# A change to a kernel

A Trainium2 kernel in raw Bass for eight cores. Each change is traced through the code before it is run; then its result is given, and at the end why.

## The inputs

From the reference program:

~~~python
kernel_name = 'mk_prb_d1_jaxref_1024_c22093'
def setup_inputs(seed: int = 0):
    np.random.seed(seed)
    _w = jnp.asarray
    def _L0_attn_setup():
        import jax, jax.numpy as jnp
        import numpy as np
        BSZ, T, DM, N = (8, 4096, 1024, 64)
        LN_EPS = 1e-05
        key = jax.random.key(seed)
        ks = jax.random.split(key, 7)
        return {'x': jax.random.normal(ks[0], (BSZ, T, DM), jnp.float32), 'log_A': jax.random.normal(ks[1], (DM, N), jnp.float32) * 0.01 - 4.0, 'B_param': jax.random.normal(ks[2], (DM, N), jnp.float32) * 0.01, 'C_param': jax.random.normal(ks[3], (DM, N), jnp.float32) * 0.01, 'D_param': jnp.ones((DM,), jnp.float32), 'log_dt': jax.random.normal(ks[4], (DM,), jnp.float32) * 0.01 - 4.0, 'ln_gamma': jnp.ones((DM,), jnp.float32), 'ln_beta': jnp.zeros((DM,), jnp.float32), 'W_out': jax.random.normal(ks[5], (DM, DM), jnp.float32) / np.sqrt(DM).astype(np.float32), 'b_out': jnp.zeros((DM,), jnp.float32)}
    _L0_attn_in = _L0_attn_setup()
    def _L0_ffn_setup():
        import jax, jax.numpy as jnp
        import numpy as np
        EMB = 1024
        FF = 4 * EMB
        def _ternary(w):
            scale = jnp.maximum(jnp.mean(jnp.abs(w)), 1e-08)
            w_t = jnp.clip(jnp.round(w / scale), -1.0, 1.0)
            return w + jax.lax.stop_gradient(w_t - w)
        key = jax.random.key(seed)
        kx, k1, k2, kb1, kb2 = jax.random.split(key, 5)
        x = jax.random.normal(kx, (4, 2048, EMB), dtype=jnp.float32)
        lim1 = 1.0 / np.sqrt(EMB)
        lim2 = 1.0 / np.sqrt(FF)
        W1 = jax.random.uniform(k1, (FF, EMB), jnp.float32, -lim1, lim1)
        b1 = jax.random.uniform(kb1, (FF,), jnp.float32, -lim1, lim1)
        W2 = jax.random.uniform(k2, (EMB, FF), jnp.float32, -lim2, lim2)
        b2 = jax.random.uniform(kb2, (EMB,), jnp.float32, -lim2, lim2)
        return {'x': x, 'W1': W1, 'b1': b1, 'W2': W2, 'b2': b2}
    _L0_ffn_in = _L0_ffn_setup()
    _d = {
        "L0_attn_x": _L0_attn_in["x"],
        "L0_attn_log_A": _L0_attn_in["log_A"],
        "L0_attn_B_param": _L0_attn_in["B_param"],
        "L0_attn_C_param": _L0_attn_in["C_param"],
        "L0_attn_D_param": _L0_attn_in["D_param"],
        "L0_attn_log_dt": _L0_attn_in["log_dt"],
        "L0_attn_ln_gamma": _L0_attn_in["ln_gamma"],
        "L0_attn_ln_beta": _L0_attn_in["ln_beta"],
        "L0_attn_W_out": _L0_attn_in["W_out"],
        "L0_attn_b_out": _L0_attn_in["b_out"],
        "L0_ffn_W1": _L0_ffn_in["W1"],
        "L0_ffn_b1": _L0_ffn_in["b1"],
        "L0_ffn_W2": _L0_ffn_in["W2"],
        "L0_ffn_b2": _L0_ffn_in["b2"],
    }
    _x0 = _d["L0_attn_x"]
    _d["L0_attn_x"] = jax.random.normal(jax.random.fold_in(jax.random.key(seed), 1), (8, 2048, 1024), dtype=_x0.dtype)
    del _x0
    return _d
~~~

## The kernel

This version passes the check below. Parts that the changes do not touch are left out, as marked.

~~~python
import math
import numpy as np
from contextlib import ExitStack
import concourse.bass as bass
import concourse.mybir as mybir
# ... lines 6 to 11 stand in the diff
AF = mybir.ActivationFunctionType
ALU = mybir.AluOpType
AX = mybir.AxisListType
T, D, NS, L, M, FF = 2048, 1024, 64, 128, 16, 4096
# ... lines 16 to 19 left out
NR = len(PAIRS)
# ... lines 21 to 25 left out
NB, BT, NF, NP = 4, 512, 32, 16
ONE8, MINUS8 = 56.0, 184.0
NRES = 7
# ... lines 29 to 34 left out
NMR = 2 * NKX
CW = (NKX + 1) * NMR
RWID = 3 * 512 + 3 * 128
K_ORDER = [0, 1, NU] + list(range(2, NU))
BC_ORDER = [NU] + list(range(NU))
CUTS = [slice(0, 512), slice(512, 1024)]
# ... lines 41 to 48 stand in the diff
    dif = ii[None, :] - ii[:, None]
    mask = dif >= 0
# ... lines 51 to 83 left out
def build_nc():
# ... lines 85 to 94 left out
    w2_in = din("w2", [NP, 128, 2048])
# ... lines 96 to 101 left out
    cID_in = din("cID", [128, 128])
# ... lines 103 to 105 left out
    def place(size):
        at = cur[0]
        cur[0] = at + (size + 31) // 32 * 32
        assert cur[0] <= 229344, cur[0]
        return at
    def at(name, cols, dt, offset):
        return nc.alloc_sbuf_tensor_at(name, [128, cols], dt, offset=offset)
    a_W1Q = place(32768)
    a_W2Q = place(32768)
    a_H0 = place(32768)
    a_H1 = place(32768)
    a_H2 = place(32768)
    a_XT = place(32768)
    a_R = place(8192)
    a_MB = place(4096)
    a_ID = place(256)
    w1q8 = at("w1q8", NF * 1024, FP8, a_W1Q)
    w1qu = w1q8[:, :].bitcast(U8)
    w1qw = w1q8[:, :].bitcast(U32)
    w2q8 = at("w2q8", NF * 1024, FP8, a_W2Q)
    w2qu = w2q8[:, :].bitcast(U8)
# ... lines 127 to 144 stand in the diff
    VTs = [at(f"VTs{i}", 512, BF16, a_H1 + 26624 + 1024 * i) for i in range(2)]
    Va = [at(f"Va{i}", 8 * RW, BF16, a_H1 + 28672 + 1024 * i) for i in range(2)]
    S = at("S", 8 * NR, F32, a_H1 + 30720)
    mst = at("mst", 8 * NR, F32, a_H1 + 31392)
    cQs = [at(f"cQsb{i}", NR, BF16, a_H1 + 32064 + 64 * i) for i in range(2)]
    gx = [at(f"gx{i}", 1024, F32, a_H2 + 4096 * i) for i in range(4)]
# ... lines 151 to 200 left out
    mb = [at(f"mb{i}", 2048, U8, a_MB + 2048 * i) for i in range(2)]
    mbw = [mb[i][:, :].bitcast(U32) for i in range(2)]
# ... lines 203 to 209 stand in the diff
    sd = small("sd", M)
    rstd = small("rstd", M)
    vt1 = small("vt1", M)
    y2 = small("y2", M)
    sd2 = small("sd2", M)
    rstd2 = small("rstd2", M)
    sa = small("sa", M)
    sb = small("sb", M)
    par = small("pars", NF + 24)
    b1s = par[:, 0:NF]
    gam8, bet8, D8 = (par[:, NF + 8 * i:NF + 8 * i + 8] for i in range(3))
    ab1 = small("ab1", NP)
    ab2 = small("ab2", NP)
    tot = small("tot", 4)
# ... lines 224 to 229 stand in the diff
    pQ = nc.alloc_psum_tensor("pQ", [128, 1024], F32)
    pY = nc.alloc_psum_tensor("pY", [128, 1024], F32)
    pW = nc.alloc_psum_tensor("pW", [128, 1024], F32)
# ... lines 233 to 239 stand in the diff
        return st.enter_context(nc.semaphore(name))
    def quad_banks(q):
# ... lines 242 to 247 stand in the diff
        return bass.AP(t, off, [[0, n], [1, width]])
    with st:
# ... lines 250 to 257 left out
        d_cid = sem("d_cid")
        d_we = sem("d_we")
        d_wo = [sem(f"d_wo{i}") for i in range(2)]
        d_res1 = [sem(f"d_res1_{i}") for i in range(3)]
# ... lines 262 to 268 stand in the diff
        d_out = [sem(f"d_out{i}") for i in range(4)]
        s_cst = sem("s_cst")
# ... lines 271 to 296 left out
        s_ssm = sem("s_ssm")
# ... lines 298 to 301 left out
        s_ab2 = sem("s_ab2")
        s_tot1 = sem("s_tot1")
        s_tot2 = sem("s_tot2")
        s_sc = sem("s_sc")
        s_thr2 = sem("s_thr2")
# ... lines 307 to 309 left out
        s_fold = sem("s_fold")
        s_q1 = sem("s_q1")
# ... lines 312 to 317 stand in the diff
        s_bs = sem("s_bs")
        s_as = sem("s_as")
        s_part = sem("s_part")
        with nc.Block() as blk:
            @blk.sync
            def _(sy):
# ... lines 324 to 334 left out
                def load_w1_sum(p):
                    src = w1_in.ap()[p, :, :]
                    if p < 3:
                        sy.dma_start(res1[p][:, :], src).then_inc(d_res1[p], 16)
                    elif p < NRES:
# ... lines 340 to 342 left out
                        sy.dma_start(kr[p - 3][:, :], src).then_inc(d_kr[p - 3], 16)
                    else:
# ... lines 345 to 347 left out
                        sy.dma_start(rw[sl][:, :], src).then_inc(d_rw[sl], 16)
# ... lines 349 to 355 left out
                def load_w1_again(n):
                    if n == 0:
                        sy.wait_ge(s_xn, 14)
                    elif n == 1:
                        sy.wait_ge(s_xn, 16)
                    elif n == 2:
                        sy.wait_ge(d_yw[0], 16 * 8)
                        sy.wait_ge(d_yw[1], 16 * 8)
                    elif n == 3:
                        sy.wait_ge(s_ssm, M)
                    elif n < 8:
                        sy.wait_ge(s_wout, M)
                    else:
                        sy.wait_ge(s_q1, NRES + 1)
                    sy.dma_start(g2[n % 8][:, :],
# ... lines 371 to 399 stand in the diff
                def load_xr(e):
                    i = slot_of(e)
# ... lines 402 to 439 left out
            def _(gp):
                gp.memset(wv[0][:, :], 0.0)
                gp.memset(wv[1][:, :], 0.0)
# ... lines 443 to 448 stand in the diff
                gp.wait_ge(s_zero, 1)
                gp.dma_start(wv[0][0:NV, :], cWE_in.ap()).then_inc(d_we, 16)
                gp.dma_start(wv[1][RW:RW + NV, :], cWE_in.ap()).then_inc(d_we, 16)
                gp.wait_ge(d_x[1], 16)
                for q in range(4):
                    gp.dma_start(woT[:, q * 2048:(q + 1) * 2048],
                                 wo_in.ap()[q, :, :]).then_inc(d_wo[q // 2], 16)
                def store_yw(i):
                    gp.wait_ge(s_yWev, i + 1)
                    gp.dma_start(scr_yw.ap()[i * 128:(i + 1) * 128, :],
# ... lines 459 to 464 stand in the diff
                    i = slot_of(e)
                    gp.wait_ge(s_xs, RES_ORDER.index(e) + 1)
                    gp.dma_start(xr[i][:, :], scr_yw.ap()[e * 128:(e + 1) * 128, :],
                                 accum_op=ALU.add).then_inc(d_acc[i], 16)
# ... lines 469 to 472 left out
            def _(ac):
# ... lines 474 to 485 left out
                def gm_evict(i):
                    k = BC_ORDER[i]
                    ac.wait_ge(s_bc, i + 1)
                    ps = pW if i % 2 == 0 else pY
                    ac.activation(gm[k][:, :], ps[:, :], AF.Copy, bias=0.0,
                                  scale=1.0).then_inc(s_gm, 1)
                def sqrt1(g):
                    ac.wait_ge(s_var, g + 1)
                    ac.activation(sd.ap().unsqueeze(2)[:, 2 * g:2 * g + 2, :],
                                  mv3[:, 2 * g:2 * g + 2, 1:2], AF.Sqrt,
                                  bias=cst[:, 2:3]).then_inc(s_sq1, 1)
                def sqrt2(g):
                    ac.wait_ge(s_rs, g + 1)
                    ac.activation(sd2[:, 2 * g:2 * g + 2], y2[:, 2 * g:2 * g + 2], AF.Sqrt,
                                  bias=cst[:, 2:3]).then_inc(s_sq2, 1)
                def normalise(c):
# ... lines 502 to 504 left out
                    ac.activation(xn[c % 4][:, :], gx[c % 4][:, :], AF.Identity,
                                  bias=sb[:, c:c + 1],
                                  scale=rstd[:, c:c + 1]).then_inc(s_xn, 1)
                def xT_evict(c):
# ... lines 509 to 513 left out
                    ac.activation(xT[:, c * 1024:(c + 1) * 1024], xbank[c % 2],
                                  AF.Copy, bias=0.0, scale=1.0).then_inc(s_xTev, 1)
# ... lines 516 to 544 left out
                def yW_evict(i):
# ... lines 546 to 548 left out
                    ac.activation(yws[i % 2][:, :], pO[i][:, :], AF.Copy,
                                  bias=0.0, scale=1.0).then_inc(s_yWev, 1)
                gm_evict(0)
                ac.wait_ge(s_mrg, 1)
                ac.activation(mrow[0:NMR, :], pQ[0:NMR, 512:1024], AF.Copy, bias=0.0,
                              scale=1.0).then_inc(s_mev, 1)
# ... lines 555 to 580 left out
                for c in range(2, M):
# ... lines 582 to 594 left out
                    if c % 2 == 0 and c // 2 + 2 < 8:
                        sqrt1(c // 2 + 2)
# ... lines 597 to 603 stand in the diff
                        src = pA[n % 8].rearrange("p (k t) -> p k t", k=4)
                    else:
                        dst = h[b][:, f * BT:(f + 1) * BT]
                        src = pA[n % 8]
# ... lines 608 to 628 stand in the diff
                                  scale=1.0).then_inc(s_copy, 1)
                def scale_residual(e):
                    i = slot_of(e)
                    ac.wait_ge(d_xy[i], 16 * slot_use(e))
                    ac.activation(xr[i][:, :], xr[i][:, :], AF.Identity, bias=sb[:, e:e + 1],
                                  scale=sa[:, e:e + 1]).then_inc(s_xs, 1)
# ... lines 635 to 649 left out
            def _(dv):
                dv.memset(cst[:, 0:1], 0.0)
                dv.memset(cst[:, 1:2], 1.0)
# ... lines 653 to 658 stand in the diff
                    if c < 4:
                        dv.wait_ge(d_x[c], 16)
# ... lines 661 to 668 left out
                def stats_pair(g):
                    stats(2 * g)
                    stats(2 * g + 1)
                    dv.drain()
                    aggregate(g)
                def finish_pair(g):
                    cs = slice(2 * g, 2 * g + 2)
                    dv.wait_ge(s_sq1, g + 1)
                    dv.reciprocal(rstd[:, cs], sd[:, cs])
                    dv.drain()
# ... lines 679 to 683 left out
                    dv.drain()
                    dv.tensor_tensor(y2[:, cs], vt1[:, cs], rstd[:, cs],
                                     ALU.mult).then_inc(s_rs, 1)
                    dv.tensor_scalar(sa[:, cs], rstd[:, cs], 1.0, None, ALU.add)
                def finish_pair2(g):
                    cs = slice(2 * g, 2 * g + 2)
                    dv.wait_ge(s_sq2, g + 1)
                    dv.reciprocal(rstd2[:, cs], sd2[:, cs])
                    dv.drain()
                def power(k):
                    dv.tensor_tensor(wk[k][:, :], wk[k - 1][:, :], lG[:, :],
                                     ALU.mult).then_inc(s_w, 1)
# ... lines 696 to 702 left out
                dv.drain()
                dv.tensor_tensor(wk[0][:, :], lC, lB, ALU.mult).then_inc(s_w, 1)
                dv.tensor_scalar(lG[:, :], lA[:, :], LAM0, -TSn, ALU.subtract, ALU.mult)
                dv.drain()
                power(1)
                dv.drain()
# ... lines 709 to 742 left out
                def make_V(c):
# ... lines 744 to 746 left out
                    else:
                        dv.tensor_tensor(S3[:, :, :], S3[:, :, :], q3, ALU.add).then_inc(s_S, 1)
                    dv.drain()
                    if c >= 2:
                        dv.wait_ge(s_vtr, c - 1)
                    dv.tensor_tensor(v3[c % 2][:, :, 0:NR], S3[:, :, :], m3[:, :, :],
                                     ALU.mult).then_inc(s_vm, 1)
# ... lines 754 to 764 left out
                for k in range(NKX):
                    r0 = k * (k + 1) // 2
                    inst = dv.tensor_tensor(
# ... lines 768 to 770 left out
                inst.then_inc(s_vm, 1)
# ... lines 772 to 776 left out
                dv.drain()
# ... lines 778 to 784 left out
                for c in range(2, M):
# ... lines 786 to 791 left out
                        finish_pair2(2)
                    if c % 2 == 0 and c // 2 + 2 < 8:
# ... lines 794 to 804 stand in the diff
                    cs = slice(p * 2048, (p + 1) * 2048)
                    ws = slice(p * 512, (p + 1) * 512)
                    dv.tensor_scalar(mb[p % 2][:, :], src[:, :], thr[:, o + 2:o + 3], MINUS8,
                                     ALU.is_lt, ALU.mult)
                    dv.tensor_scalar(dst8[:, cs], src[:, :], thr[:, o + 1:o + 2], ONE8,
                                     ALU.is_gt, ALU.mult)
                    dv.drain()
                    dv.tensor_tensor(dstw[:, ws], dstw[:, ws], mbw[p % 2],
                                     ALU.bitwise_or).then_inc(done, 1)
# ... lines 814 to 820 stand in the diff
                    elif p < NRES:
                        src = kr[p - 3]
                    else:
                        n = p - NRES
# ... lines 825 to 844 stand in the diff
                    return dv.tensor_tensor(dst[:, cs, :], in0[:, cs, :], in1[:, cs, :], op, saturate=False)
                bs3 = [halves_of(bs[i], 512) for i in range(3)]
                def prep(e):
                    i = slot_of(e)
                    dv.wait_ge(d_acc[i], 16 * slot_use(e))
                    dv.tensor_tensor(xr[i][:, :], xr[i][:, :], bo_bc[:, :], ALU.add)
                def a_sum_1(q):
                    dv.tensor_tensor(a_sum_at(q)[0], h_half(2 * q, 0), h_half(2 * q + 1, 1),
                                     ALU.add).then_inc(s_as, 1)
                def a_sum_2(q):
                    dv.tensor_tensor(a_sum_at(q)[1], h_half(2 * q, 0), h_half(2 * q, 1),
                                     ALU.add).then_inc(s_as, 1)
                def a_sum_3(q):
                    dv.tensor_tensor(a_sum_at(q)[2], h_half(2 * q + 1, 0), h_half(2 * q + 1, 1),
                                     ALU.add).then_inc(s_as, 1)
                def a_differences(q):
                    dv.tensor_tensor(h_half(2 * q + 1, 0), h_half(2 * q + 1, 0),
                                     h_half(2 * q, 0), ALU.subtract).then_inc(s_as, 1)
                    dv.tensor_tensor(h_half(2 * q, 1), h_half(2 * q, 1),
                                     h_half(2 * q + 1, 1), ALU.subtract).then_inc(s_as, 1)
                def quad(q):
                    i1, i2 = slot_of(2 * q), slot_of(2 * q + 1)
                    lo, hi = CUTS
                    bank = quad_banks(q)
# ... lines 869 to 872 left out
                    dv.drain()
                    dv.tensor_tensor(fold[1][:, :], bank["c"], fold[0][:, :],
                                     ALU.subtract).then_inc(s_part, 1)
# ... lines 876 to 885 left out
                    dv.drain()
                    dv.tensor_tensor(x11, x11, fold[0][:, :], ALU.subtract)
                    dv.tensor_tensor(x22, x22, fold[1][:, :], ALU.add).then_inc(s_fold, 1)
                    dv.drain()
                    dv.wait_ge(s_mm2, products_done(q, "m3"))
                    dv.tensor_tensor(x12, x12, bank["a"], ALU.add).then_inc(s_ep, 1)
                    dv.tensor_tensor(x22, x22, bank["a"], ALU.add)
                    dv.drain()
                    dv.tensor_tensor(x22, x22, bank["d"], ALU.add).then_inc(s_ep, 1)
# ... lines 895 to 898 left out
                    dv.tensor_tensor(x21, x21, bank["b"], ALU.add).then_inc(s_ep, 1)
                    dv.tensor_tensor(x11, x11, bank["b"], ALU.add)
                    dv.drain()
# ... lines 902 to 908 stand in the diff
                dv.tensor_tensor(bo_bc[:, :], bo_bc[:, :], b2_bc[:, :], ALU.add).then_inc(s_bias, 1)
                b_sum(bs3[1], w2h[:, 0, 0, :, :], w2h[:, 0, 1, :, :], ALU.add, 0,
                      1).then_inc(s_bs, 1)
                b_sum(bs3[2], w2h[:, 1, 0, :, :], w2h[:, 1, 1, :, :], ALU.add, 0,
                      1).then_inc(s_bs, 1)
                dv.drain()
                a_sum_1(0)
# ... lines 916 to 922 stand in the diff
                      0, 1).then_inc(s_bs, 1)
                for q in range(NQ):
                    quad(q)
            @blk.tensor
            def _(te):
                def bc_pair(ps, k):
                    for hf in range(2):
                        r = 2 * k + hf
                        inst = te.matmul(ps[:, hf * 512:(hf + 1) * 512],
                                         sel8[0:2 * NU, r * 128:(r + 1) * 128], mrg[0:2 * NU, :],
                                         start=True, stop=True)
                    inst.then_inc(s_bc, 1)
                def transpose_x(c):
                    te.wait_ge(s_xn, c + 1)
                    if c >= 2:
# ... lines 938 to 944 stand in the diff
                    if c >= 1:
                        te.wait_ge(s_S, c)
                    for b in range(8):
                        inst = te.matmul(pQ[:, b * NR:(b + 1) * NR],
                                         xn[c % 4][:, b * 128:(b + 1) * 128], cQs[c % 2][:, :],
                                         start=True, stop=True)
                    inst.then_inc(s_Q, 1)
                def transpose_V(c):
# ... lines 953 to 955 left out
                    for i in range(4):
                        inst = te.transpose(vbank[:, i * 128:(i + 1) * 128],
                                            Va[c % 2][:, i * 128:(i + 1) * 128], cID[:, :])
                    inst.then_inc(s_vtr, 1)
# ... lines 960 to 970 left out
                def ssm_state(c):
                    te.wait_ge(s_vt, c + 1)
                    for b in range(8):
                        inst = te.matmul(pY[:, b * 128:(b + 1) * 128],
# ... lines 975 to 977 left out
                    inst.then_inc(s_ssm, 1)
                def wout(i):
# ... lines 980 to 984 left out
                    for hf in range(2):
                        if i == 0:
                            te.wait_ge(d_wo[hf], 32)
                        for b in range(8):
                            q = hf * 4096 + b * 512
                            inst = te.matmul(pO[i][:, hf * 512:(hf + 1) * 512],
# ... lines 991 to 993 left out
                    inst.then_inc(s_wout, 1)
# ... lines 995 to 998 left out
                for hf in range(2):
                    inst = te.matmul(pW[:, hf * 512:(hf + 1) * 512],
                                     selb[0:2, hf * 128:(hf + 1) * 128], rD[0:2, :],
                                     start=True, stop=True)
                inst.then_inc(s_bc, 1)
                def moment(k):
                    te.wait_ge(s_w, k + 1)
                    inst = te.matmul(pQ[0:NMR, 512:1024], cC[:, k * NMR:(k + 1) * NMR],
                                     wk[k][:, :], start=(k == 0), stop=(k == NKX - 1))
                    if k == NKX - 1:
                        inst.then_inc(s_mrow, 1)
                def moment_columns():
                    te.wait_ge(s_mev, 1)
                    mom = pQ[:, 0:8 * NKX].rearrange("p (k h j) -> p j k h", h=2, j=4)
                    for j in range(4):
                        inst = te.matmul(mom[:, j, :, :], mrow[0:NMR, j * 128:(j + 1) * 128],
                                         cC[0:NMR, NKX * NMR:CW], start=True, stop=True)
                    inst.then_inc(s_mom, 1)
# ... lines 1017 to 1025 left out
                moment_columns()
                te.wait_ge(s_gm, 2)
# ... lines 1028 to 1034 stand in the diff
                chunk_Q(0)
                te.wait_ge(s_gm, NU + 1)
# ... lines 1037 to 1058 left out
                te.wait_ge(s_tot1, 1)
                te.matmul(pQ[:, 0:1], onesf[:, :], tot[:, 0:1],
# ... lines 1061 to 1067 stand in the diff
                        te.wait_ge(s_vt, M)
                    if n == 2:
                        te.wait_ge(s_yTev, M)
                    if n == 4:
# ... lines 1072 to 1092 stand in the diff
                                         start=(i == 0 and not onto), stop=(i == 15),
                                         skip_group_check=onto)
                    inst.then_inc(s_mm2, 1)
                def quad(q):
                    bank = quad_banks(q)
                    t1, t2 = 2 * q, 2 * q + 1
                    n_as = 5 * q
                    a_sum = a_sum_at(q)
                    if q == 0:
                        te.wait_ge(s_gelu, 3 * NF + 28)
                    elif q == 1:
                        te.wait_ge(s_gelu, NB * NF)
# ... lines 1105 to 1119 left out
                    product(bank["a"], h_half(t1, 0), w2h[:, 0, 1, :, :], onto=True)
                    te.wait_ge(s_copy, 2 * q + 2)
                    if q == 0:
                        te.wait_ge(s_bs, 5)
                    product(bank["b"], h_half(t2, 1), w2h[:, 1, 0, :, :], onto=True)
# ... lines 1125 to 1133 stand in the diff
def kernel(**inputs):
    consts = _host_constants()
# ... lines 1136 to 1139 left out
    def cols(a):
# ... lines 1141 to 1175 left out
~~~

## The check

Each version is built for the chip and then run in the instruction-level simulator with its race detector on. The run must end, and the outputs must be finite and agree with the reference within bounds. A version can fail by a data race, a semaphore race, a deadlock, NaN or inf, wrong values, a read of memory that it has not written, or a refusal by the build. The simulator fills memory that was never written with NaN and refuses most reads of bytes that still belong to an earlier tile.

## Change 1, to the kernel above

~~~diff
--- before.py
+++ after.py
@@ -6,6 +6,8 @@
 from concourse.bass_utils import run_bass_kernel_spmd
 F32 = mybir.dt.float32
 BF16 = mybir.dt.bfloat16
+F16 = mybir.dt.float16
+I8 = mybir.dt.int8
 FP8 = mybir.dt.float8e4
 U8 = mybir.dt.uint8
 U32 = mybir.dt.uint32
@@ -41,8 +43,17 @@
 RES_ORDER = [0, 1, 2, 3] + [e for q in range(2, M // 2) for e in (2 * q + 1, 2 * q)]
 PRODUCTS = ["m1", "m5", "m2", "m6", "m3", "m4", "m7"]
 NQ = M // 2
-N_TOT2 = 74
-W2_ORDER = list(range(3, NP)) + [0, 1, 2]
+NG = NF // 2
+Q_TOT2 = 6
+GELU_ORDER = ["c22", "c11", "c21", "c12"]
+SUM_SLOT = [0, 1, 2, 3, 0, 1, 4, 5, 0, 1, 4, 5, 0, 1, 4, 5]
+W2_SLOT = [0, 1, 2, 0, 0, 3, 4, 0, 3, 4, 0, 3, 4, 0, 3, 4]
+ABS_AT_GROUP = {15 + 2 * i: i for i in range(9)}
+ABS_AT_QUAD = {0: [9, 10], 1: [11], 2: [12], 3: [13], 4: [14], 5: [15]}
+QUANT_AT_QUAD = {7: 0, 8: 1, 10: 2, 12: 3, 14: 4}
+N_IN_QUADS = len(QUANT_AT_QUAD)
+def use_of(slots, i):
+    return sum(1 for k in range(i + 1) if slots[k] == slots[i])
 def _host_constants():
     c = {}
     ii = np.arange(L, dtype=np.float64)
@@ -127,18 +138,30 @@
     w2qw = w2q8[:, :].bitcast(U32)
     h = [at("h0", NF * BT, BF16, a_H0), at("h1", NF * BT, BF16, a_H1),
          at("h2", NF * BT, BF16, a_H2), at("h3", NF * BT, BF16, a_W1Q)]
-    xT = at("xT", M * 1024, BF16, a_XT)
+    xT = at("xT", M * 1024, F16, a_XT)
     res1 = [at(f"res1_{i}", 2048, F32, a_W1Q + 8192 * (i + 1)) for i in range(3)]
     kr = [at(f"kr{i}", 2048, F32, a_W2Q + 8192 * i) for i in range(4)]
     rw = [at("rwA", 2048, F32, a_W1Q), at("rwB", 2048, F32, a_XT + 24576),
           at("rwC", 2048, F32, a_XT + 16384)]
     g2 = [at(f"g2_{i}", 2048, F32, (a_H2 if i < 4 else a_H1) + 8192 * (i % 4))
           for i in range(8)]
-    p2 = [at("p2_0", 2048, F32, a_XT), at("p2_1", 2048, F32, a_R),
-          at("p2_2", 2048, F32, a_XT + 8192)]
+    ws = [kr[0], kr[1], kr[2], kr[3], g2[6], g2[7]]
+    p2 = [at("p2_0", 2048, F32, a_XT), at("p2_1", 2048, F32, a_H2 + 24576),
+          at("p2_2", 2048, F32, a_H1 + 24576), at("p2_3", 2048, F32, a_R),
+          at("p2_4", 2048, F32, a_XT + 8192)]
+    sgq = [at(f"sgq{i}", 2048, I8, a_W2Q + 16384 + 2048 * i) for i in range(2)]
+    sgm = [at(f"sgm{i}", 2048, I8, a_MB + 2048 * i) for i in range(2)]
+    t1 = at("t1", 2048, F16, a_R)
+    t2 = at("t2", 2048, F16, a_R + 4096)
+    t4 = at("t4", 2048, F16, a_W2Q + 28672)
+    ss = [[at(f"ss{i}_{k}", 512, FP8, a_MB + 2048 * i + 512 * k) for k in range(4)]
+          for i in range(2)]
+    u2t = [at(f"u2t{i}", 512, F32, a_W2Q + 20480 + 2048 * i) for i in range(2)]
+    u3t = at("u3t", 512, F32, a_W2Q + 24576)
+    c21t = at("c21t", 512, F32, a_W2Q + 26624)
     u = [[at(f"u{i}_{k}", D, BF16, a_H0 + 10240 * i + 2048 * k) for k in range(NU + 1)]
          for i in range(2)]
-    xn = [at(f"xn{i}", D, BF16, a_H0 + 20480 + 2048 * i) for i in range(4)]
+    xn = [at(f"xn{i}", D, F16, a_H0 + 20480 + 2048 * i) for i in range(4)]
     yT = [at(f"yT{i}", D, BF16, a_H0 + 28672 + 2048 * i) for i in range(2)]
     woT = at("woT", 8 * 1024, BF16, a_H1)
     gm = [at(f"gm{k}", D, BF16, a_H1 + 16384 + 2048 * k) for k in range(NU + 1)]
@@ -203,7 +226,7 @@
     junk = at("junk", 2048, BF16, a_MB)
     cID = at("cIDb", 128, BF16, a_ID)
     def small(name, cols, dt=F32):
-        return at(name, cols, dt, place(cols * (2 if dt == BF16 else 4)))
+        return at(name, cols, dt, place(cols * (4 if dt in (F32, U32) else 2)))
     cst = small("cst", 4)
     bns = small("bns", M * 12)
     mv = small("mv", 2 * M)
@@ -224,6 +247,8 @@
     thr = small("thr", 8)
     onesf = small("onesf", 128)
     dump = small("dump", 2)
+    cID16 = small("cID16", 128, F16)
+    sgn = small("sgn", 1, U32)
     nc.const_aps.register(F32, 0.0, cst[:, 0:1])
     nc.const_aps.register(F32, 1.0, cst[:, 1:2])
     pX = nc.alloc_psum_tensor("pX", [128, 1024], F32)
@@ -233,7 +258,7 @@
     ptile = [pQ, pY, pW, pX]
     pA = [t_[:, hf * 512:(hf + 1) * 512] for t_ in ptile for hf in range(2)]
     pO = [pX if i == M - 1 else pW for i in range(M)]
-    xbank = [pX[:, 0:512].bitcast(BF16), pX[:, 512:1024].bitcast(BF16)]
+    xbank = [pX[:, 0:512].bitcast(F16), pX[:, 512:1024].bitcast(F16)]
     vbank = pQ[:, 512:1024].bitcast(BF16)
     st = ExitStack()
     def sem(name):
@@ -242,6 +267,19 @@
         t0, t1 = (pW, pX) if q % 2 == 1 else (pQ, pY)
         return {"a": t0[:, 0:512], "b": t0[:, 512:1024],
                 "c": t1[:, 0:512], "d": t1[:, 512:1024]}
+    def strassen_banks(g):
+        return {n: pA[4 * (g % 2) + i] for i, n in enumerate("abcd")}
+    def gelu_done(g, name):
+        return NF + 4 * g + GELU_ORDER.index(name) + 1
+    def sign_of(p):
+        return (sgq if p < N_IN_QUADS else sgm)[p % 2]
+    def w1_block(f, half):
+        return w1q8[:, f * 1024 + half * 512:f * 1024 + (half + 1) * 512]
+    def x_half(b, half):
+        return xT[:, b * 4096:(b + 1) * 4096].rearrange(
+            "p (c m) -> p c m", c=4)[:, :, half * 512:(half + 1) * 512]
+    def x_sum(t_):
+        return t_.ap().rearrange("p (c m) -> p c m", c=4)
     def products_done(q, name):
         return 7 * q + PRODUCTS.index(name) + 1
     def bc_row(t, off, n=128, width=D):
@@ -262,7 +300,8 @@
         d_kr = [sem(f"d_kr{i}") for i in range(4)]
         d_rw = [sem(f"d_rw{i}") for i in range(3)]
         d_g2 = [sem(f"d_g2_{i}") for i in range(8)]
-        d_p2 = [sem(f"d_p2_{i}") for i in range(3)]
+        d_ws = [sem(f"d_ws{i}") for i in range(6)]
+        d_p2 = [sem(f"d_p2_{i}") for i in range(5)]
         d_yw = [sem(f"d_yw{i}") for i in range(2)]
         d_bias = sem("d_bias")
         d_xy = [sem(f"d_xy{i}") for i in range(4)]
@@ -312,6 +351,17 @@
         s_q2 = sem("s_q2")
         s_mm1 = sem("s_mm1")
         s_gelu = sem("s_gelu")
+        s_th1 = sem("s_th1")
+        s_th = sem("s_th")
+        s_sg = sem("s_sg")
+        s_t = sem("s_t")
+        s_s12 = sem("s_s12")
+        s_s3 = sem("s_s3")
+        s_s4 = sem("s_s4")
+        s_p6, s_p7, s_p5 = sem("s_p6"), sem("s_p7"), sem("s_p5")
+        s_p2, s_p4, s_p3 = sem("s_p2"), sem("s_p4"), sem("s_p3")
+        s_u2, s_u3 = sem("s_u2"), sem("s_u3")
+        s_c22, s_c21, s_c12 = sem("s_c22"), sem("s_c21"), sem("s_c12")
         s_mm2 = sem("s_mm2")
         s_ep = sem("s_ep")
         s_bias = sem("s_bias")
@@ -371,29 +421,39 @@
                                  w1_in.ap()[NRES + n, :, :]).then_inc(d_g2[n % 8], 16)
                 def load_w2_sum(i):
                     if i < 4:
-                        sy.wait_ge(s_q1, 3 + i + 1)
+                        sy.wait_ge(s_q1, 4 + i)
+                    elif i in (6, 7):
+                        sy.wait_ge(s_q1, NRES + i + 1)
                     else:
                         sy.wait_ge(s_ab2, i - 3)
-                    sy.dma_start(kr[i % 4][:, :],
-                                 w2_in.ap()[W2_ORDER[i], :, :]).then_inc(d_kr[i % 4], 16)
-                def load_w2(n):
-                    if n == 0:
+                    b = SUM_SLOT[i]
+                    sy.dma_start(ws[b][:, :], w2_in.ap()[i, :, :]).then_inc(d_ws[b], 16)
+                def load_w2(p):
+                    if p == 0:
                         sy.wait_ge(s_mm1, NF)
-                    elif n == 1:
-                        sy.wait_ge(s_ssm, M)
-                    elif n == 2:
-                        sy.wait_ge(s_mm1, 2 * NF)
+                    elif p == 1:
+                        sy.wait_ge(s_q1, NRES + 4)
+                    elif p == 2:
+                        sy.wait_ge(s_ab2, NP)
+                    elif p == 3:
+                        sy.wait_ge(s_q2, 1)
+                    elif p == 4:
+                        sy.wait_ge(s_q2, 4)
+                    elif p in (5, 6):
+                        sy.wait_ge(s_p3, NG)
                     else:
-                        sy.wait_ge(s_q2, n + 1)
-                    sy.dma_start(p2[n % 3][:, :], w2_in.ap()[3 + n, :, :]).then_inc(d_p2[n % 3], 16)
-                for n in (0, 1, 3, 4, 2, 5, 6, 7, 8):
+                        sy.wait_ge(s_q2, p - 2)
+                    b = W2_SLOT[p]
+                    sy.dma_start(p2[b][:, :], w2_in.ap()[p, :, :]).then_inc(d_p2[b], 16)
+                for n in (0, 1, 3, 4, 2, 5, 6, 7):
                     load_w1_again(n)
-                for i in range(NP):
+                for i in range(4):
                     load_w2_sum(i)
-                load_w2(0)
-                load_w2(1)
-                for n in range(2, NP - 3):
-                    load_w2(n)
+                load_w1_again(8)
+                for i in range(4, NP):
+                    load_w2_sum(i)
+                for p in range(NP):
+                    load_w2(p)
                 sy.wait_ge(s_q2, NP)
                 sy.dma_start(bo_bc[:, :], bc_row(bout, 0)).then_inc(d_bias, 16)
                 sy.dma_start(b2_bc[:, :], bc_row(b2, 0)).then_inc(d_bias, 16)
@@ -443,6 +503,7 @@
                 gp.memset(Va[0][:, :], 0.0)
                 gp.memset(Va[1][:, :], 0.0).then_inc(s_zero, 1)
                 gp.dma_start(cID[:, :], cID_in.ap()).then_inc(d_cid, 16)
+                gp.dma_start(cID16[:, :], cID_in.ap()).then_inc(d_cid, 16)
                 gp.dma_start(sel8[0:2 * NU, :], cS_in.ap()).then_inc(d_sel, 16)
                 gp.dma_start(cQ[:, :], cQ_in.ap()).then_inc(d_tab, 16)
                 gp.dma_start(PF[:, :], cP_in.ap()).then_inc(d_tab, 16)
@@ -459,6 +520,22 @@
                                  yws[i % 2][:, :]).then_inc(d_yw[i % 2], 16)
                 for i in range(M):
                     store_yw(i)
+                def s_3(g):
+                    if g >= 2:
+                        gp.wait_ge(s_p7, g - 1)
+                    gp.tensor_tensor(ss[g % 2][2][:, :], w1_block(2 * g, 0),
+                                     w1_block(2 * g + 1, 0), ALU.subtract,
+                                     saturate=False).then_inc(s_s3, 1)
+                def s_4(g):
+                    gp.wait_ge(s_s12, g + 1)
+                    if g >= 2:
+                        gp.wait_ge(s_p3, g - 1)
+                    gp.tensor_tensor(ss[g % 2][3][:, :], w1_block(2 * g, 1), ss[g % 2][1][:, :],
+                                     ALU.subtract, saturate=False).then_inc(s_s4, 1)
+                gp.wait_ge(s_q1, NP)
+                for g in range(NG):
+                    s_3(g)
+                    s_4(g)
                 for i in range(2):
                     gp.wait_ge(d_yw[i], 16 * 8)
                 def add_projection(e):
@@ -597,7 +674,7 @@
                     yW_evict(c - 1)
                 yW_evict(M - 1)
                 def gelu(b, f):
-                    n = b * NF + f
+                    n = f if b == 0 else NF + f
                     ac.wait_ge(s_mm1, n + 1)
                     if b == 0:
                         dst = h0t[:, :, f % 2, f // 2, :]
@@ -608,21 +685,45 @@
                     ac.activation(dst, src, AF.Gelu,
                                   bias=b1s[:, f:f + 1]).then_inc(s_gelu, 1)
                 def abs2(i):
-                    ac.wait_ge(d_kr[i % 4], 16 * (i // 4 + 2))
-                    if i < 13:
-                        dst = kr[i % 4]
-                    else:
-                        ac.wait_ge(s_ab2, i)
-                        dst = junk
-                    ac.activation(dst[:, :], kr[i % 4][:, :], AF.Abs,
+                    b = SUM_SLOT[i]
+                    ac.wait_ge(d_ws[b], 16 * use_of(SUM_SLOT, i))
+                    ac.activation(ws[b][:, :], ws[b][:, :], AF.Abs,
                                   accum_out=ab2[:, i:i + 1]).then_inc(s_ab2, 1)
-                done = 0
-                for b in range(NB):
-                    for f in range(NF):
-                        gelu(b, f)
-                        if done < NP and b * NF + f == 24 + 3 * done:
-                            abs2(done)
-                            done += 1
+                def sign2(p):
+                    b = W2_SLOT[p]
+                    ac.wait_ge(d_p2[b], 16 * use_of(W2_SLOT, p))
+                    if p == 0:
+                        ac.wait_ge(s_th, 1)
+                    if p >= 2:
+                        ac.wait_ge(s_q2, p - 1)
+                    ac.activation(sign_of(p)[:, :], p2[b][:, :], AF.Sign,
+                                  bias=thr[:, 5:6]).then_inc(s_sg, 1)
+                def gelu_part(b, f, src):
+                    ac.activation(h[b][:, f * BT:(f + 1) * BT], src, AF.Gelu,
+                                  bias=b1s[:, f:f + 1]).then_inc(s_gelu, 1)
+                for f in range(NF):
+                    gelu(0, f)
+                    if f in ABS_AT_GROUP:
+                        abs2(ABS_AT_GROUP[f])
+                for g in range(NG):
+                    if g == 12:
+                        ac.wait_ge(s_q2, 3)
+                    ac.wait_ge(s_c22, g + 1)
+                    gelu_part(2, 2 * g + 1, u3t[:, :])
+                    ac.wait_ge(s_p2, g + 1)
+                    gelu_part(1, 2 * g, strassen_banks(g)["a"])
+                    if g in QUANT_AT_QUAD:
+                        sign2(QUANT_AT_QUAD[g])
+                    ac.wait_ge(s_c21, g + 1)
+                    gelu_part(1, 2 * g + 1, c21t[:, :])
+                    ac.wait_ge(s_c12, g + 1)
+                    gelu_part(2, 2 * g, u2t[g % 2][:, :])
+                    for i in ABS_AT_QUAD.get(g, []):
+                        abs2(i)
+                for f in range(NF):
+                    gelu(3, f)
+                    if f % 2 == 1 and N_IN_QUADS + f // 2 < NP:
+                        sign2(N_IN_QUADS + f // 2)
                 def copy_partial(q, i, name, bank):
                     ac.wait_ge(s_mm2, products_done(q, name))
                     ac.activation(fold[i][:, :], quad_banks(q)[bank], AF.Copy, bias=0.0,
@@ -653,6 +754,7 @@
                 dv.memset(cst[:, 2:3], EPS)
                 dv.memset(cst[:, 3:4], 0.0)
                 dv.memset(onesf[:, :], 1.0)
+                dv.memset(sgn[:, :].bitcast(U8), MINUS8)
                 dv.memset(tot[:, :], 0.0).then_inc(s_cst, 1)
                 mv3 = mv.ap().rearrange("p (c two) -> p c two", two=2)
                 def stats(c):
@@ -794,11 +896,12 @@
                         stats_pair(c // 2 + 2)
                     if c % 2 == 1 and c // 2 + 2 < 8:
                         finish_pair2(c // 2 + 2)
-                def set_threshold(src, o):
+                def set_threshold(src, o, done):
                     dv.tensor_scalar(thr[:, o:o + 1], src, 1.0 / (FF * D), 1e-8,
                                      ALU.mult, ALU.max)
                     dv.drain()
-                    dv.tensor_scalar(thr[:, o + 1:o + 2], thr[:, o:o + 1], 0.5, None, ALU.mult)
+                    dv.tensor_scalar(thr[:, o + 1:o + 2], thr[:, o:o + 1], 0.5, None,
+                                     ALU.mult).then_inc(done, 1)
                     dv.tensor_scalar(thr[:, o + 2:o + 3], thr[:, o:o + 1], -0.5, None, ALU.mult)
                     dv.drain()
                 def quant(src, dst8, dstw, p, o, done):
@@ -814,7 +917,7 @@
                 dv.wait_ge(s_ab1, NP)
                 dv.tensor_reduce(tot[:, 0:1], ab1[:, :], AX.X, ALU.add).then_inc(s_tot1, 1)
                 dv.wait_ge(s_sc, 1)
-                set_threshold(pQ[:, 0:1], 0)
+                set_threshold(pQ[:, 0:1], 0, s_th1)
                 for p in range(NP):
                     if p < 3:
                         src = res1[p]
@@ -825,20 +928,82 @@
                         dv.wait_ge(d_g2[n % 8], 16 * (n // 8 + 1))
                         src = g2[n % 8]
                     quant(src, w1qu, w1qw, p, 0, s_q1)
-                dv.wait_ge(s_ab2, NP)
-                dv.tensor_reduce(tot[:, 1:2], ab2[:, :], AX.X, ALU.add).then_inc(s_tot2, 1)
-                dv.wait_ge(s_sc, 2)
-                dv.tensor_copy(tot[:, 2:3], pA[(N_TOT2 + 4) % 8][:, 0:1]).then_inc(s_thr2, 1)
+                def quant2(p):
+                    cs = slice(p * 2048, (p + 1) * 2048)
+                    wc = slice(p * 512, (p + 1) * 512)
+                    b = W2_SLOT[p]
+                    dv.wait_ge(d_p2[b], 16 * use_of(W2_SLOT, p))
+                    dv.tensor_scalar(w2qu[:, cs], p2[b][:, :], thr[:, 5:6], ONE8,
+                                     ALU.is_gt, ALU.mult)
+                    dv.drain()
+                    dv.wait_ge(s_sg, p + 1)
+                    dv.scalar_tensor_tensor(w2qw[:, wc], sign_of(p)[:, :].bitcast(U32),
+                                            sgn[:, 0:1], w2qw[:, wc], ALU.bitwise_and,
+                                            ALU.bitwise_or).then_inc(s_q2, 1)
+                def s_12(g):
+                    dv.tensor_tensor(ss[g % 2][0][:, :], w1_block(2 * g + 1, 0),
+                                     w1_block(2 * g + 1, 1), ALU.add, saturate=False)
+                    dv.drain()
+                    if g >= 2:
+                        dv.wait_ge(s_s4, g - 1)
+                    dv.tensor_tensor(ss[g % 2][1][:, :], ss[g % 2][0][:, :], w1_block(2 * g, 0),
+                                     ALU.subtract, saturate=False).then_inc(s_s12, 1)
+                def make_u2(g):
+                    bank = strassen_banks(g)
+                    dv.wait_ge(s_p6, g + 1)
+                    if g >= 2:
+                        dv.wait_ge(s_gelu, gelu_done(g - 2, "c12"))
+                    dv.tensor_tensor(u2t[g % 2][:, :], bank["a"], bank["b"],
+                                     ALU.add).then_inc(s_u2, 1)
+                dv.wait_ge(s_ssm, M)
                 dv.drain()
-                set_threshold(tot[:, 2:3], 4)
-                for p in range(NP):
-                    if p < 3:
-                        src = kr[p + 1]
-                    else:
-                        n = p - 3
-                        dv.wait_ge(d_p2[n % 3], 16 * (n // 3 + 1))
-                        src = p2[n % 3]
-                    quant(src, w2qu, w2qw, p, 4, s_q2)
+                dv.tensor_tensor(x_sum(t1), x_half(2, 0), x_half(1, 0), ALU.subtract)
+                s_12(0)
+                dv.drain()
+                dv.tensor_tensor(x_sum(t2), x_half(2, 1), x_sum(t1), ALU.subtract).then_inc(s_t, 1)
+                dv.tensor_tensor(x_half(2, 0), x_half(2, 1), x_half(2, 0),
+                                 ALU.subtract).then_inc(s_t, 1)
+                dv.drain()
+                dv.wait_ge(s_ab2, 4)
+                dv.tensor_tensor(x_sum(t4), x_half(1, 1), x_sum(t2), ALU.subtract).then_inc(s_t, 1)
+                s_12(1)
+                make_u2(0)
+                for g in range(NG):
+                    bank = strassen_banks(g)
+                    dv.wait_ge(s_p7, g + 1)
+                    if g >= 1:
+                        dv.wait_ge(s_gelu, gelu_done(g - 1, "c22"))
+                    dv.drain()
+                    dv.tensor_tensor(u3t[:, :], u2t[g % 2][:, :], bank["c"],
+                                     ALU.add).then_inc(s_u3, 1)
+                    dv.drain()
+                    dv.wait_ge(s_p5, g + 1)
+                    dv.tensor_tensor(u3t[:, :], u3t[:, :], bank["d"], ALU.add).then_inc(s_c22, 1)
+                    if g + 1 < NG:
+                        make_u2(g + 1)
+                    if g + 2 < NG:
+                        s_12(g + 2)
+                    dv.wait_ge(s_p4, g + 1)
+                    if g >= 1:
+                        dv.wait_ge(s_gelu, gelu_done(g - 1, "c21"))
+                    dv.tensor_tensor(c21t[:, :], u2t[g % 2][:, :], bank["c"],
+                                     ALU.add).then_inc(s_c21, 1)
+                    dv.wait_ge(s_p3, g + 1)
+                    dv.tensor_tensor(u2t[g % 2][:, :], u2t[g % 2][:, :], bank["d"],
+                                     ALU.add).then_inc(s_c12, 1)
+                    if g == Q_TOT2 - 1:
+                        dv.wait_ge(s_ab2, NP)
+                        dv.tensor_reduce(tot[:, 1:2], ab2[:, :], AX.X, ALU.add).then_inc(s_tot2, 1)
+                    if g == Q_TOT2:
+                        dv.wait_ge(s_sc, 2)
+                        dv.tensor_copy(tot[:, 2:3], bank["b"][:, 0:1]).then_inc(s_thr2, 1)
+                        dv.drain()
+                        set_threshold(tot[:, 2:3], 4, s_th)
+                    if g in QUANT_AT_QUAD:
+                        quant2(QUANT_AT_QUAD[g])
+                dv.wait_ge(s_gelu, NF + 4 * NG)
+                for p in range(N_IN_QUADS, NP):
+                    quant2(p)
                 def b_sum(dst, in0, in1, op, part, parts):
                     c = 16 // parts
                     cs = slice(part * c, (part + 1) * c)
@@ -902,7 +1067,7 @@
                     dv.wait_ge(s_mm2, products_done(q, "m7"))
                     dv.tensor_tensor(x11, x11, bank["c"], ALU.add).then_inc(s_ep, 1)
                 dv.drain()
-                dv.wait_ge(s_mm1, 3 * NF)
+                dv.wait_ge(s_p3, NG)
                 b_sum(bs3[0], w2h[:, 0, 0, :, :], w2h[:, 1, 1, :, :], ALU.add, 0,
                       1).then_inc(s_bs, 1)
                 dv.wait_ge(d_bias, 32)
@@ -916,7 +1081,7 @@
                 a_sum_2(0)
                 b_sum(w2h[:, 0, 1, :, :], w2h[:, 0, 1, :, :], w2h[:, 1, 1, :, :], ALU.subtract,
                       0, 1).then_inc(s_bs, 1)
-                dv.wait_ge(s_mm1, 4 * NF)
+                dv.wait_ge(s_mm1, 2 * NF)
                 a_sum_3(0)
                 a_differences(0)
                 b_sum(w2h[:, 1, 0, :, :], w2h[:, 1, 0, :, :], w2h[:, 0, 0, :, :], ALU.subtract,
@@ -938,7 +1103,7 @@
                         te.wait_ge(s_xTev, c - 1)
                     for b in range(8):
                         inst = te.transpose(xbank[c % 2][:, b * 128:(b + 1) * 128],
-                                            xn[c % 4][:, b * 128:(b + 1) * 128], cID[:, :])
+                                            xn[c % 4][:, b * 128:(b + 1) * 128], cID16[:, :])
                     inst.then_inc(s_T, 1)
                 def chunk_Q(c):
                     te.wait_ge(s_u, c + 1)
@@ -1028,7 +1193,7 @@
                 bc_pair(pY, 2)
                 te.wait_ge(s_gm, 3)
                 bc_pair(pW, 3)
-                te.wait_ge(d_cid, 16)
+                te.wait_ge(d_cid, 32)
                 transpose_x(0)
                 transpose_V(0)
                 transpose_x(1)
@@ -1061,7 +1226,7 @@
                           start=True, stop=True).then_inc(s_sc, 1)
                 wout(M - 1)
                 def mm1(b, f):
-                    n = b * NF + f
+                    n = f if b == 0 else NF + f
                     if b == 0:
                         te.wait_ge(s_q1, f // 2 + 1)
                     if n == 1:
@@ -1072,21 +1237,70 @@
                         te.wait_ge(s_yWev, M - 1)
                     if n == 6:
                         te.wait_ge(s_yWev, M)
-                    if n >= 8:
+                    if b == 0 and n >= 8:
                         te.wait_ge(s_gelu, n - 7)
-                    if n == N_TOT2:
-                        te.wait_ge(s_gelu, n - 3)
-                        te.wait_ge(s_tot2, 1)
-                        te.matmul(pA[(n + 4) % 8][:, 0:1], onesf[:, :], tot[:, 1:2],
-                                  start=True, stop=True).then_inc(s_sc, 1)
-                    if n == N_TOT2 + 4:
-                        te.wait_ge(s_thr2, 1)
+                    if b == 3 and f < 8:
+                        te.wait_ge(s_gelu, gelu_done(NG - 2 + f // 4, "c11"))
+                        te.wait_ge(s_c21, NG - 1 + f // 4)
+                        te.wait_ge(s_c12, NG - 1 + f // 4)
+                    elif b == 3:
+                        te.wait_ge(s_gelu, NF + 4 * NG + f - 7)
                     x3 = xT[:, b * 4096:(b + 1) * 4096].rearrange("p (c k t) -> p k c t", c=4, k=8)
                     for k in range(8):
                         inst = te.matmul(pA[n % 8],
                                          w1q8[:, f * 1024 + k * 128:f * 1024 + (k + 1) * 128],
                                          x3[:, k, :, :], start=(k == 0), stop=(k == 7))
                     inst.then_inc(s_mm1, 1)
+                def x_cols(b, half):
+                    return xT[:, b * 4096:(b + 1) * 4096].rearrange(
+                        "p (c k t) -> p k c t", c=4, k=8)[:, 4 * half:4 * half + 4, :, :]
+                def t_cols(t_):
+                    return t_.ap().rearrange("p (c k t) -> p k c t", c=4, k=4)
+                def half_product(ps, w, x, onto=False):
+                    for k in range(4):
+                        inst = te.matmul(ps, w[:, k * 128:(k + 1) * 128], x[:, k, :, :],
+                                         start=(k == 0 and not onto), stop=(k == 3),
+                                         skip_group_check=onto)
+                    return inst
+                def open_quad(g):
+                    bank = strassen_banks(g)
+                    if g < 2:
+                        te.wait_ge(s_gelu, NF - 4 + 4 * g)
+                    else:
+                        te.wait_ge(s_gelu, gelu_done(g - 2, "c11"))
+                    half_product(bank["a"], w1_block(2 * g, 0), x_cols(1, 0))
+                    te.wait_ge(s_s12, g + 1)
+                    te.wait_ge(s_t, 1)
+                    if g == Q_TOT2 + 2:
+                        te.wait_ge(s_thr2, 1)
+                    half_product(bank["b"], ss[g % 2][1], t_cols(t2)).then_inc(s_p6, 1)
+                def partial_quad(g):
+                    bank = strassen_banks(g)
+                    te.wait_ge(s_s3, g + 1)
+                    te.wait_ge(s_t, 2)
+                    if g >= 2:
+                        te.wait_ge(s_c21, g - 1)
+                    half_product(bank["c"], ss[g % 2][2], x_cols(2, 0)).then_inc(s_p7, 1)
+                    if g >= 2:
+                        te.wait_ge(s_c12, g - 1)
+                    half_product(bank["d"], ss[g % 2][0], t_cols(t1)).then_inc(s_p5, 1)
+                def close_quad(g):
+                    bank = strassen_banks(g)
+                    te.wait_ge(s_u2, g + 1)
+                    half_product(bank["a"], w1_block(2 * g, 1), x_cols(1, 1),
+                                 onto=True).then_inc(s_p2, 1)
+                    te.wait_ge(s_u3, g + 1)
+                    te.wait_ge(s_t, 3)
+                    half_product(bank["c"], w1_block(2 * g + 1, 1), t_cols(t4),
+                                 onto=True).then_inc(s_p4, 1)
+                    te.wait_ge(s_c22, g + 1)
+                    te.wait_ge(s_s4, g + 1)
+                    half_product(bank["d"], ss[g % 2][3], x_cols(2, 1),
+                                 onto=True).then_inc(s_p3, 1)
+                    if g == Q_TOT2:
+                        te.wait_ge(s_tot2, 1)
+                        te.matmul(bank["b"][:, 0:1], onesf[:, :], tot[:, 1:2],
+                                  start=True, stop=True).then_inc(s_sc, 1)
                 def product(ps, a, b, onto=False):
                     for i in range(16):
                         inst = te.matmul(ps, a[:, i, :], b[:, i, :],
@@ -1125,9 +1339,16 @@
                     te.wait_ge(s_as, n_as + 5)
                     te.wait_ge(s_part, q + 1)
                     product(bank["c"], h_half(t1, 1), halves_of(bs[2], 512), onto=True)
-                for b in range(NB):
-                    for f in range(NF):
-                        mm1(b, f)
+                for f in range(NF):
+                    mm1(0, f)
+                open_quad(0)
+                for g in range(NG):
+                    partial_quad(g)
+                    if g + 1 < NG:
+                        open_quad(g + 1)
+                    close_quad(g)
+                for f in range(NF):
+                    mm1(3, f)
                 for q in range(NQ):
                     quad(q)
     return nc
~~~

### Trace

1. The diff in order.
- New dtypes F16, I8; constants `NG=16`, `Q_TOT2=6`, slot tables.
- Buffers: `xT`, `xn`, `xbank` become F16; new `ws`, five `p2`, `sgq`, `sgm`, `t1`, `t2`, `t4`, `ss`, `u2t`, `u3t`, `c21t`; smalls `cID16`, `sgn`.
- Semaphores: `d_ws`, two more `d_p2`, and `s_th1` to `s_c12`.
- Sync queue: reordered W1 and W2 loads.
- GpSimd: a cID16 load, `s_3`, `s_4`.
- ScalarE: Abs, Sign, and Gelu by groups.
- VectorE: `quant2`, Strassen sums, u2, u3, c21, c12.
- TensorE: tiles b=1,2 of mm1 become a Strassen–Winograd product.

2. Algebra, with A rows f=2g, 2g+1 and K halves, B = x halves of tiles 1 and 2. The stationary blocks are A11=`w1_block(2g,0)`, A12=(2g,1), A21=(2g+1,0), A22=(2g+1,1). B11=x(1,0), B21=x(1,1), B12=x(2,0), B22=x(2,1). S1=A21+A22, S2=S1−A11, S3=A11−A21, S4=A12−S2. T1=B12−B11, T2=B22−T1, T4 is written as B21−T2, and x(2,0) becomes B22−B12 in place. P1=A11B11 in a, P6=S2T2 in b; u2=a+b. P7=S3(B22−B12) in c; P5=S1T1 in d. u3=u2+P7; C22=u3+P5. C11=a+A12B21. C21=u3+A22(B21−T2), as c accumulates P7+P4. C12=u2+P5+S4B22. Every sign agrees. FP8 holds S values within ±4 exactly.

3. Is 56 the fp8 code for 1 and 184 for −1? 56=0x38 and 184=0xB8. `sgn` is set to 0xB8B8B8B8. The Sign output int8 is −1=0xFF, 0 or 1. `0xFF & 0xB8`=0xB8, while `1 & 0xB8`=0, and `0 & 0xB8`=0. With w > thr the first instruction gives 0x38. With bias thr[5]=+half, Sign(w+half) is −1 for w<−half. The OR is right. The pointer scalar `sgn` is U32, and raw-bit mode takes a 4-byte pointer's raw bits, as the Trainium skill's page on DVE scalar operands states.

4. `memset` on `sgn[:, :].bitcast(U8)` writes four bytes per partition of 184. `small("sgn",1,U32)` places 4 bytes, padded to 32. `quant2` reads far later on the same queue, after many drains. Closed.

5. Memory of the sums. `ss0` covers a_MB..2048 and `ss1` the second 2048; these alias `mb`, `junk` and `sgm`. `s_12(0)` on VectorE follows all quants on its queue, with waits between. `s_3` waits `s_q1` NP. Is `junk` still used by ScalarE? The old abs2 use is gone; an abs1 use precedes `s_ab1`, which VectorE waited on. `sgm` is first written by sign2(5), after all gelu groups of the quads: the last c12 gelu follows p3(15), which ends use of `ss`. sign2(5) is issued after gelu(3,1), needing mm1 33 and 34 on the in-order TensorE. Closed.

6. t1,t2 at a_R, 8192 bytes; `p2[3]` also is a_R. p2[3] is used first by p=5, which waits `s_p3` 16. Prior tenants of a_R are hidden small uses; the old p2_1 load waited `s_ssm` M, and now VectorE waits `s_ssm` M before t1. That matches. t4 is at a_W2Q+28672, inside kr[3] (24576..32768). kr[3] is used by w2 sum i=3, whose Abs is counted by `s_ab2` 4, and the wait stands before t4. SUM_SLOT uses slot 3 once only. u2t at 20480..24576 lies in kr[2], slot 2, used by i=2 only; u3t and c21t lie in kr[3]. sgq at 16384..20480 lies in kr[2] too. All are written after `s_ab2` 4. Closed.

7. w2q8 output of quant2 p=0 writes bytes 0..2048 of a_W2Q, within kr[0]. kr[0] serves sums i=0,4,8,12 and kr[1] i=1,5,9,13. quant2(0) at g=7 follows `s_ab2` NP at g=5. In-quad p=0..4 write bytes 0..10240; sgq starts at 16384. p=8 writes 16384..18432 and p=10 20480..22528, after `s_gelu` NF+64, thus after u2t, u3t and c21t reads. sgq p=4 was read by VectorE earlier. Closed.

8. p2 buffers. p2_0 at a_XT holds tile 0 of xT (8192 bytes); p=0 waits `s_mm1` 32. p2_4 at a_XT+8192 is tile 1; p=6 waits `s_p3` 16. p2_1 at a_H2+24576 is g2[3], and h2 f=24..31 live there. p=1 waits `s_q1` 11, meaning n=3 quantised; n=11? Loads run n=0..8, so g2[3] is used once. gelu writes h2 f=24 at g=12, after `s_q2` 3 at g==12 (p=1 quantised at g=8). sign2(1) precedes on ScalarE. Closed. p2_2 at a_H1+24576 is g2[7], also ws[5]; p=2 waits `s_ab2` 16. h1 f=24 at g=12: quant2(2) at g=10 makes `s_q2` 3. At g=12 does ScalarE waiting on `s_q2` 3 deadlock? quant2(2) on VectorE at g=10 needs sign2(2) at ScalarE g=10 and the load. Fine. ws[4]=g2[6] at H1+16384: h1 f=16 is written at g=8, and ws[4] Abs i=14 is at ABS_AT_QUAD g=4. i=15 at g=5. Closed. i=6 waits `s_q1` 14 (g2[6] n=6 is p=13); i=7 waits 15. n=8 reloads g2[0]. Closed.

9. ScalarE order for abs: groups f=15..31 odd give i=0..8; quads give 9..15. Load i=4 waits `s_ab2` 1; i=8 waits 5 and slot 0 last read at i=4; i=10 (slot 4, last i=6) waits 7. Load 4 follows load_w1_again(8), which waits `s_q1` 8. Does abs2(6) at f=27 wait a load needing `s_q1` 14, while mm1 f=28.. needs `s_q1` 15? VectorE quantises independent of ScalarE. Fine. Load 5 waits `s_ab2` 2. VectorE at `s_ab2` 4 needs f=21. Fine.

10. load_w2(p=0) waits mm1 32. p=3 (slot 0) waits `s_q2` 1; quant2(0)'s VectorE completion follows sign2(0) through `s_sg`. p=4 reuses slot 0, waits `s_q2` 4; quant2(3) sits at g=12, quant2(4) at g=14. p=5,6 wait `s_p3` 16; p=7 waits 5 (slot 0, p=4). p=8 slot 3 waits 6, prior p=5. p=9 slot 4 waits 7, prior p=6. Closed.

11. PSUM. `pA[n%8]` with even quads 0..3, odd 4..7. open_quad(0) waits `s_gelu` 28, groups 24..27 in banks 0..3; open_quad(1) waits 32. open_quad(2): bank a waits c11 of g=0; bank b's reader make_u2(0) precedes `s_u2`. Total at g=6 writes bank b (index 1) column 0 after close, once u2(6) has read it; VectorE copies it at g=6. open_quad(8) waits `s_thr2` 1. VectorE g=5 signals `s_tot2` after c12; TensorE close_quad(6) waits it. By then open_quad(7) is issued already. VectorE waits `s_sc` 2 at g=6 after p3(6). No cycle.

12. onto accumulation: a's `close` product without start follows open's start, with bits set; the VectorE reads do not change bits. Is bank a being read by make_u2 while P2 writes? It waits `s_u2`. c waits `s_u3`; d waits `s_c22`. c11 gelu reads bank a after `s_p2`. VectorE reads d for c12 after `s_p3`. The Trainium skill's PSUM page states that first_mm clears only its own bank, so quads do not interfere.

13. ScalarE–VectorE cycle: VectorE g needs gelu c22 of g−1, and make_u2(g+1) needs c12 of g−1. ScalarE c12(g−1) needs VectorE c12(g−1), done earlier. sign2(0) at g=7 on ScalarE waits `s_th` set at VectorE g=6. sign2(p≥2) waits `s_q2` p−1. Sign2(2) at g=10 needs q2 1. Fine.

14. VectorE same-engine pairs: S1→S2 has a drain. u2t from make_u2(g+1) is read after `dv.drain()` next trip; c21 in trip g reads u2t[g%2], earlier drained. The in-place c12 follows c21's read of u2t: WAR on one engine, with only the wait for `s_p3` between. First t1 and x(2,0): T2 reads x_half(2,1) and t1 after a drain; `x_half(2,0)` is overwritten after t1's read, behind the same drain. t4 reads t2 after a drain. `s_12(1)` writes ss1. `s_12(g+2)` rewrites ss0[0], read by p5(g), waited `s_p5`; ss0[1] read by p6(g) and s_4(g), waited. Does VectorE know xT is evicted? `s_ssm` M: ssm of the last chunk follows transposes on TensorE, but xT evictions are `s_xTev`. ssm_state waits `s_vt`, a ScalarE or VectorE increment in left-out lines. ScalarE evicts xT chunks 4..11 for tiles 1 and 2; transposition of chunk 13 waits `s_xTev` 12, ahead of ssm's last. Closed.

15. GpSimd `s_3(g)` reads fp8 on w1q8 after `s_q1` 16. `s_4` waits s12. Its ss slot 3 waits p3(g−2); slot 2 waits p7(g−2). h3 aliases w1q8 (a_W1Q) : gelu(3,f) writes h3 f's 1024 bytes at f*1024, the same bytes as block f of w1q8, after mm1(3,f) has read it. Blocks of f are 1024 wide fp8, so exact. sign2 and s_4 reads are done by then.

16. The race between PE b=3 and quads: mm1(3,f<4) uses banks 0..3, n=32+f; waits c11(14), `s_c21` 15, `s_c12` 15. f 4..7 waits c11(15), 16, 16. Bank b: u2 read before `s_c21`. f≥8 waits `s_gelu` 96+f−7. Right. gelu n=NF+f waits `s_mm1` n+1, and `src=pA[n%8]`. `h[3]` counts: final total 128=NB*NF; `3*NF+28` at q=0 is f=27. Right.

17. cID16 loads F32 input into F16 on GpSimd, which may cast; `d_cid` 32 covers both. FP8 stationary with F16 moving: chunk_Q has xn F16 stationary with `cQs` BF16 moving, both 2-byte floats; the Trainium skill does not say mixing is refused. Other readers of `xn` are TensorE and possibly left-out VectorE lines.

18. GpSimd's `store_yw` queue and `add_projection` now stand behind `s_3`/`s_4`, which end near quad 15. `add_projection` needs `s_xs` from later ScalarE work. No cycle: the earlier yw waits precede w1 loads n=2, and `store_yw` for all i is issued before `s_3`.

19. `load_w1_again(2)` waits `d_yw`, unchanged. Removed wait `s_mm1` 3*NF before b_sum bs3[0] is replaced by `s_p3` 16; bs likely lies in xT tiles, and tile 3 is read until 2*NF. The placement of `bs` is in left-out lines; the old wait 3*NF meant tiles 0..2 done, and `s_p3` 16 means the same. But p2_0 and p2_4 lie in tiles 0 and 1, and quants on VectorE precede; sign2's last is waited through `s_sg`.

20. Forecast: the riskiest new access is the reuse of kr[2], kr[3] for `t4`, `u2t`, `u3t`, `c21t`, closed by `dv.wait_ge(s_ab2, 4)`. Remaining doubt sits with builder rules on mixed dtypes and fp16 precision. A pass is the likelier forecast.

Verdict before the run: it passes the check (chance of passing: 66 in 100).

### Result

The version was refused by the build.

~~~text
AssertionError: tensor_tensor: in0 and in1 cannot both be in PSUM; an instruction reads at most one non-scalar input from PSUM (copy one to SBUF first)
  line 1357, in kernel: nc = build_nc()
  line 750, in build_nc: @blk.vector
  line 970, in _: make_u2(0)
  line 956, in make_u2: dv.tensor_tensor(u2t[g % 2][:, :], bank["a"], bank["b"],
~~~

## Trying a fix

The message says that a `tensor_tensor` may take only one non-scalar input from PSUM, and that `make_u2(0)` gives it two. The change set this off with `dv.tensor_tensor(u2t[g % 2][:, :], bank["a"], bank["b"],`: `strassen_banks(g)` returns entries of `pA`, and these are halves of PSUM tensors. The product P1 lies in `a` and P6 in `b`. The Trainium skill's PSUM page sets the same limit, because a second PSUM input is read as zeros. A repair can put one product in SBUF before the sum. P1 must also stay alone in `a`, since C11 accumulates there, so summing on TensorE in `a` will not do. `u2t[g % 2]` is already free after the two waits and can take the copy of `b`; a drain then orders the sum behind it. The other printed sums of the quads read one bank each.

~~~diff
--- before.py
+++ after.py
@@ -954,5 +954,7 @@
                     if g >= 2:
                         dv.wait_ge(s_gelu, gelu_done(g - 2, "c12"))
-                    dv.tensor_tensor(u2t[g % 2][:, :], bank["a"], bank["b"],
+                    dv.tensor_copy(u2t[g % 2][:, :], bank["b"])
+                    dv.drain()
+                    dv.tensor_tensor(u2t[g % 2][:, :], u2t[g % 2][:, :], bank["a"],
                                      ALU.add).then_inc(s_u2, 1)
                 dv.wait_ge(s_ssm, M)
~~~

Each instruction now reads one bank. The copy stands behind `s_p6` and behind the Gelu that last read this `u2t`, and `s_u2` still rises once per quad, after both reads, so no count and no space changes. The build had not reached `quant2` or the TensorE block, so the U32 pointer scalar, the float16 operands beside fp8 and bf16 and the open accumulations may still be refused. That doubt outweighs any risk in the patch. Chance of passing: 66 in 100.

The patched version passed the check.

The pass confirms the cause, and also that the build accepts the later `quant2` and TensorE code that the forecast doubted. The patch cures the fault: the copy and the sum in `make_u2` each read one bank. It keeps the whole change and adds one copy and one drain per quad to the VectorE queue. No other printed place needs mending. Speed was not timed, and the patched version was not run on a chip.

## Why change 1 failed

The deciding rule is a limit on the operands of one VectorE instruction, and the Trainium skill's PSUM page gives it for tensor inputs. Semaphores and event order play no part. Before the change no sum of this kind existed: the groups of tiles 1 and 2 were accumulated whole in one bank each, and the printed epilogue sums pair one bank with `fold` or a residual half.

On a chip. The build refuses this version, so no program exists and nothing reaches a chip.

The trace in hindsight. Steps 11 and 12 state nothing false about these banks, but they passed over the fault. Step 11 followed bank "b" to "make_u2(0)" for ordering, and step 12 asked whether bank a is "being read by make_u2 while P2 writes". Each treated the reads as a question of time only. No step asked whether one VectorE instruction may take both banks as inputs. The PSUM page cited in step 12 carries the limit.

Step 20 put the remaining doubt on "mixed dtypes and fp16 precision". A builder rule did decide the run, but it was the one on PSUM operands, which the step did not name. The patched version passed with the mixed dtypes unchanged.

Two other steps hold a false statement. Step 18 puts the `store_yw` queue behind `s_3`/`s_4`, but the code issues every `store_yw(i)` before the first `s_3`, as the end of that step itself says; only `add_projection` stands behind them. Step 15 says that the reads of sign2 are done before gelu(3,f) writes `h3`, but sign2(5) to sign2(15) run between those calls. No harm follows, because sign2 reads the `p2` buffers and none of them lies at `a_W1Q`. Neither touches the result.

To carry over. When a change adds a VectorE two-input instruction on matmul results, trace each input to its allocation: two tensor inputs in PSUM are refused, however well the waits order them.
